# A change to a kernel

A Trainium2 kernel in Tile for eight cores. Each change is traced through the code before it is run; then its result is given, and at the end why.

## The inputs

From the reference program:

~~~python
kernel_name = 'mk_adaln_d2_jaxref_r8_a22627'
~~~

The reference program's inputs, by name, type and shape, before any split over the cores:

~~~text
L0_attn_x: bfloat16 [1, 2048, 128]
L0_attn_time_decay: bfloat16 [128, 1]
L0_attn_time_first: bfloat16 [128, 1]
L0_attn_time_mix: bfloat16 [1, 1, 128]
L0_attn_Wk: bfloat16 [128, 128]
L0_attn_Wv: bfloat16 [128, 128]
L0_attn_Wr: bfloat16 [128, 128]
L0_attn_Wo: bfloat16 [128, 128]
L0_ffn_Wg: bfloat16 [128, 8]
L0_ffn_bg: bfloat16 [8]
L0_ffn_W1: bfloat16 [8, 128, 512]
L0_ffn_b1: bfloat16 [8, 512]
L0_ffn_W2: bfloat16 [8, 512, 128]
L0_ffn_b2: bfloat16 [8, 128]
L0_ffn_Ws1: bfloat16 [1, 128, 512]
L0_ffn_bs1: bfloat16 [1, 512]
L0_ffn_Ws2: bfloat16 [1, 512, 128]
L0_ffn_bs2: bfloat16 [1, 128]
L0_c: bfloat16 [1, 128]
L0_wmod: bfloat16 [128, 768]
L1_attn_Wq: bfloat16 [128, 128]
L1_attn_bq: bfloat16 [128]
L1_attn_Wk: bfloat16 [128, 128]
L1_attn_bk: bfloat16 [128]
L1_attn_Wv: bfloat16 [128, 128]
L1_attn_bv: bfloat16 [128]
L1_ffn_router_w: bfloat16 [8, 128]
L1_ffn_wg: bfloat16 [8, 128, 512]
L1_ffn_wu: bfloat16 [8, 128, 512]
L1_ffn_wd: bfloat16 [8, 512, 128]
L1_c: bfloat16 [1, 128]
L1_wmod: bfloat16 [128, 768]
~~~

## The kernel

This version passes the check below. Parts that the changes do not touch are left out, as marked.

~~~python
import math
from contextlib import ExitStack
import ml_dtypes
import numpy as np
import concourse.bass as bass
from concourse import mybir
BF = mybir.dt.bfloat16
F32 = mybir.dt.float32
U32 = mybir.dt.uint32
I32 = mybir.dt.int32
A = mybir.AluOpType
AF = mybir.ActivationFunctionType
AX = mybir.AxisListType
ALL = [list(range(8))]
E60 = float(np.float32(math.exp(60.0)))
class Loom:
    LAT = 0.2
    def __init__(self, **pools):
        self.free, self.events, self.chains = {}, {}, []
        self.pools = {k: [0.0] * n for k, n in pools.items()}
    def add(self, gen, rank=0.0, at=0.0):
        item = [at, rank, gen, None]
        if self.advance(item):
            self.chains.append(item)
    def advance(self, item):
        while True:
            h = next(item[2], None)
            if h is None:
                return False
            if h[0] == "set":
                self.events[h[1]] = item[0]
            elif h[0] == "delay":
                item[0] += h[1]
            elif h[0] == "put":
                self.pools[h[1]] = sorted(self.pools[h[1]] + [item[0]] * h[2])
            elif h[0] == "spawn":
                self.add(h[1], item[1], item[0])
            else:
                item[3] = h
                return True
    def run(self):
        while self.chains:
            best = None
            for it in self.chains:
                at, rank, _, h = it
                if h[0] == "wait":
                    if h[1] not in self.events:
                        continue
                    key = -1e9
                elif h[0] == "get":
                    if len(self.pools[h[1]]) < h[2]:
                        continue
                    key = max(at, self.pools[h[1]][h[2] - 1]) + rank
                else:
                    f = self.free.get(h[0], 0.0)
                    key = max(at, f) + rank - 0.1 * max(0.0, f - at)
                if best is None or key < best[0]:
                    best = (key, it)
            assert best is not None, [(it[3]) for it in self.chains]
            it = best[1]
            h = it[3]
            if h[0] == "wait":
                it[0] = max(it[0], self.events[h[1]])
            elif h[0] == "get":
                it[0] = max(it[0], self.pools[h[1]][h[2] - 1])
                del self.pools[h[1]][: h[2]]
            else:
                t = max(it[0], self.free.get(h[0], 0.0)) + h[1]
                self.free[h[0]] = t
                it[0] = t + self.LAT
            if not self.advance(it):
                self.chains.remove(it)
def input_shard_spec():
    s = ("core_a", "core_b", "hbm")
    return {
        "L1_attn_Wq": (s, None),
        "L1_attn_bq": (s,),
        "L1_attn_Wk": (s, None),
        "L1_attn_bk": (s,),
        "L1_attn_Wv": (s, None),
        "L1_attn_bv": (s,),
    }
def kernel(tc, ins, outs):
    nc = tc.nc
    out = outs[0]
    V, S, G, T, SP = nc.vector, nc.scalar, nc.gpsimd, nc.tensor, nc.sync
# ... lines 87 to 107 left out
    def t_(shape, dt, name):
        return sb.tile(shape, dt, name=name)
    def big(shape, dt=F32):
        return ps.tile(shape, dt, name="big", bufs=2)
    def sm(shape, dt=F32):
        return ps.tile(shape, dt, name="sm", bufs=4)
    pid = SP.partition_id()
    X = t_([128, 3, 128], BF, "X")
    V.memset(X[:, 2, :], 0.0)
    xd = ins["L0_attn_x"]
    WA = t_([128, 4, 128], BF, "WA")
# ... lines 119 to 125 left out
    S.dma_start(out=cols[:, 0:1], in_=ins["L0_c"][0, :].rearrange("(p o) -> p o", o=1))
    S.dma_start(out=cols[:, 1:2], in_=ins["L1_c"][0, :].rearrange("(p o) -> p o", o=1))
    S.dma_start(out=wmod[:, 0, :], in_=ins["L0_wmod"][:, :])
    G.dma_start(out=cols[:, 4:5], in_=ins["L0_attn_time_mix"][0, 0, :].rearrange("(p o) -> p o", o=1))
    G.dma_start(out=cols[:, 2:3], in_=ins["L0_attn_time_decay"][:, :])
    S.dma_start(out=WA[:, 0, :], in_=ins["L0_attn_Wk"][:, :])
    S.dma_start(out=WA[:, 1, :], in_=ins["L0_attn_Wv"][:, :])
# ... lines 133 to 140 left out
    BG = t_([128, 8], BF, "BG")
# ... lines 142 to 160 left out
    WQ = t_([16, 4, 128], BF, "WQ")
# ... lines 162 to 171 left out
    BV = t_([128, 48], BF, "BV")
# ... lines 173 to 176 left out
    V.memset(ones[:], 1.0)
    ident = t_([128, 128], BF, "ident")
    G.affine_select(
        out=ident[:], in_=ones[:, 0:128], pattern=[[1, 128]], base=0, channel_multiplier=-1,
        compare_op=A.is_equal, fill=0.0,
    )
# ... lines 183 to 192 left out
    RW = [t_([39, 8, 128], BF, f"RW{t}") for t in range(2)]
# ... lines 194 to 196 left out
    rwT = t_([128, 8], BF, "rwT")
    iop = t_([128, 1], F32, "iop")
    kz = t_([128, 2], F32, "kz")
    sel_f = t_([128, 2], F32, "sel_f")
    zt = t_([128, 128], BF, "zt")
    tri = t_([128, 128], BF, "tri")
    triT = t_([128, 128], BF, "triT")
    Mp = t_([128, 16, 128], BF, "Mp")
    Vs = t_([128, 16, 2, 128], BF, "Vs")
    bqc_f = t_([128, 1], F32, "bqc_f")
    G.memset(stk[:], 0.0)
    G.iota(iop[:], pattern=[[0, 1]], base=0, channel_multiplier=1, allow_small_or_imprecise_dtypes=True)
    G.memset(zt[:], 0.0)
    G.affine_select(out=tri[:], in_=zt[:], pattern=[[-1, 128]], base=0, channel_multiplier=1,
                    compare_op=A.is_ge, fill=-1e30)
    G.affine_select(out=triT[:], in_=zt[:], pattern=[[1, 128]], base=0, channel_multiplier=-1,
# ... lines 213 to 217 left out
    identf = t_([41, 41], F32, "identf")
    G.tensor_copy(out=identf[:], in_=ident[0:41, 0:41])
    G.memset(ohb[:], 0.0)
    for t in range(2):
# ... lines 222 to 233 left out
    def modulation(l):
        c_, o_ = cols[:, l : l + 1], sc_f[:, l : l + 1]
        if l == 0:
            S.activation(th[:], cols[:, 0:2], AF.Tanh, scale=0.5)
            V.scalar_tensor_tensor(out=sc[:], in0=th[:], scalar=1.0, in1=cols[:, 0:2], op0=A.add, op1=A.mult)
            V.scalar_tensor_tensor(out=sc_f[:], in0=th[:], scalar=1.0, in1=cols[:, 0:2], op0=A.add, op1=A.mult)
        pm = sm([128, 6])
        for i in range(6):
            T.matmul(pm[:, i : i + 1], lhsT=wmod[:, l, i * 128 : (i + 1) * 128], rhs=sc[:, l : l + 1], start=True, stop=True)
        V.scalar_tensor_tensor(out=modT[:, 6 * l : 6 * l + 6], in0=pm[:], scalar=0.5, in1=addc[:], op0=A.mult, op1=A.add)
    def gates_pe(l):
        V.tensor_scalar(out=scb[:, l, :], in0=ones[:, 0:128], scalar1=sc_f[:, l : l + 1], scalar2=None, op0=A.mult)
        pg = sm([128, 2, 128])
        for i in range(2):
            T.matmul(pg[:, i, :], lhsT=scb[:, l, :], rhs=wmod[:, l, 256 + 384 * i : 384 + 384 * i], start=True, stop=True)
        return pg
    def gates(l, pg, i):
        v_, g_, o_ = pg[:, i, :], gs[:, 2 * l + i, :], gaB[:, 2 * l + i, :]
        V.tensor_scalar(out=g_, in0=v_, scalar1=0.0, scalar2=2.0, op0=A.is_ge, op1=A.mult)
        V.tensor_scalar(out=g_, in0=g_, scalar1=-1.0, scalar2=None, op0=A.add)
        V.scalar_tensor_tensor(out=o_, in0=v_, scalar=0.5, in1=g_, op0=A.mult, op1=A.mult)
        V.scalar_tensor_tensor(out=o_, in0=o_, scalar=0.25, in1=g_, op0=A.max, op1=A.mult)
    kkp = t_([128, 2, 2, 129], F32, "kk")
    V.memset(kkp[:, :, :, 0:1], 0.0)
# ... lines 258 to 266 left out
    def ln_stats(xt, n, act=False):
        st = wk.tile([128, 3, 6], F32, name="st")
        mv = wk.tile([128, 3, 2], F32, name="mv")
        rs = wk.tile([128, 3], F32, name="rs")
        for i in range(n):
            V.bn_stats(out=st[:, i, :], in_=xt[:, i, :])
            V.bn_aggr(out=mv[:, i, :], in_=st[:, i, :])
        V.tensor_scalar(out=rs[:, 0:n], in0=mv[:, 0:n, 1], scalar1=1e-5, scalar2=None, op0=A.add)
        if act:
            S.activation(rs[:, 0:n], rs[:, 0:n], AF.Ln)
            S.activation(rs[:, 0:n], rs[:, 0:n], AF.Exp, scale=-0.5)
        else:
            G.tensor_tensor(out=rs[:, 0:n], in0=rs[:, 0:n], in1=nhalf[:, 0:n], op=A.pow)
        xh = wk.tile([128, 3, 128], BF, name="xh")
        for i in range(n):
            V.tensor_scalar(out=xh[:, i, :], in0=xt[:, i, :], scalar1=mv[:, i, 0:1], scalar2=rs[:, i : i + 1],
                            op0=A.subtract, op1=A.mult)
        return xh
    def ln_T(xt, ci, si, out):
        xh = ln_stats(xt, 1)
        pt = sm([128, 128], BF)
        T.transpose(pt[:], xh[:, 0, :], ident[:])
        V.tensor_scalar(out=out, in0=pt[:], scalar1=modT[:, ci : ci + 1], scalar2=modT[:, si : si + 1],
                        op0=A.mult, op1=A.add)
    def warm(n):
        pd = big([128, 512])
        for _ in range(n):
            T.matmul(pd[:], lhsT=WTm[:, 0, :], rhs=WTm[:, 0:4, :].rearrange("p a b -> p (a b)"), start=True, stop=True)
    ET = mybir.EngineType
# ... lines 296 to 301 left out
    st = wk.tile([128, 3, 6], F32, name="st")
    mv = wk.tile([128, 3, 2], F32, name="mv")
    rs = wk.tile([128, 3], F32, name="rs")
    xh = wk.tile([128, 3, 128], BF, name="xh")
    def part(i0, i1, p):
        for i in range(i0, i1):
            V.bn_stats(out=st[0:p, i, :], in_=X[0:p, i, :])
            V.bn_aggr(out=mv[0:p, i, :], in_=st[0:p, i, :])
        V.tensor_scalar(out=rs[0:p, i0:i1], in0=mv[0:p, i0:i1, 1], scalar1=1e-5, scalar2=None, op0=A.add)
        S.activation(rs[0:p, i0:i1], rs[0:p, i0:i1], AF.Ln)
        S.activation(rs[0:p, i0:i1], rs[0:p, i0:i1], AF.Exp, scale=-0.5)
    def norm(i0, i1, p):
        for i in range(i0, i1):
            V.tensor_scalar(out=xh[0:p, i, :], in0=X[0:p, i, :], scalar1=mv[0:p, i, 0:1], scalar2=rs[0:p, i : i + 1],
                            op0=A.subtract, op1=A.mult)
    part(0, 2, 128)
    V.tensor_copy(out=mixc[:, 0:1], in_=cols[:, 4:5])
    V.tensor_scalar(out=mixc[:, 1:2], in0=cols[:, 4:5], scalar1=-1.0, scalar2=1.0, op0=A.mult, op1=A.add)
    part(2, 3, 2)
    S.activation(ntd[:], cols[:, 2:3], AF.Exp)
    V.tensor_scalar(out=ntd[:], in0=ntd[:], scalar1=-1.0, scalar2=None, op0=A.mult)
    pw = sm([128, 4, 128], BF)
    for i in range(4):
        T.transpose(pw[:, i, :], WA[:, i, :], ident[:])
    for k in range(2):
        S.activation(WTm[:, k::2, :], pw[:, 0:3, :], AF.Copy, scale=mixc[:, k : k + 1])
    S.activation(dec0[:, 1:129], jrow[:], AF.Exp, scale=ntd[:, 0:1])
    S.activation(uu[:], cols[:, 3:4], AF.Exp)
    x1 = t_([128, 2, 128], F32, "x1")
# ... lines 331 to 333 left out
    for i in range(2):
        T.transpose(pt[:, i, :], xh[:, i, :], ident[:])
    T.transpose(pt[:, 2, 0:2], xh[0:2, 2, :], ident[0:2, 0:2])
    hT = t_([128, 2, 129], BF, "hT0")
    V.tensor_scalar(out=hT[:, :, 1:129], in0=pt[:, 0:2, :], scalar1=modT[:, 1:2], scalar2=modT[:, 0:1],
                    op0=A.mult, op1=A.add)
    V.tensor_scalar(out=hT[:, :, 0], in0=pt[:, 2, 0:2], scalar1=modT[:, 1:2], scalar2=modT[:, 0:1],
                    op0=A.mult, op1=A.add)
    V.tensor_scalar(out=hT[:, 0, 0:1], in0=hT[:, 0, 0:1], scalar1=tab[:, 0:1], scalar2=None, op0=A.mult)
    kvr = []
    for i in range(3):
        p = sm([128, 2, 128])
        T.matmul(p[:], lhsT=WTm[:, 2 * i, :], rhs=hT[:, :, 1:129], start=True, stop=False)
        T.matmul(p[:], lhsT=WTm[:, 2 * i + 1, :], rhs=hT[:, :, 0:128], start=False, stop=True)
        kvr.append(p)
    warm(14)
    V.tensor_scalar(out=dcy[:, :, 1:129], in0=ones[:].rearrange("p (i f) -> p i f", i=2), scalar1=dec0[:, 1:2],
                    scalar2=None, op0=A.mult)
# ... lines 352 to 354 left out
    V.tensor_scalar(out=kk[:, 0], in0=kk[:, 0], scalar1=E60, scalar2=None, op0=A.min)
    V.tensor_tensor(out=kk[:, 1], in0=kk[:, 0], in1=kvr[1][:], op=A.mult)
# ... lines 357 to 359 left out
        V.tensor_tensor_scan(out=inc[:, k].rearrange("p i f -> p (i f)"), data0=dcy[:].rearrange("p i f -> p (i f)"),
                             data1=kkp[:, k].rearrange("p i f -> p (i f)"), initial=0.0, op0=A.mult, op1=A.add)
    V.tensor_copy(out=esend[:], in_=inc[:, :, :, 128])
    er = t_([128, 2, 128], F32, "er")
    S.activation(er[:], kvr[2][:], AF.Exp, scale=-1.0)
    eall = t_([128, 8, 4], F32, "eall")
    with tc.collective(replica_groups=ALL, shared_outs=[eall[:]], sems=1) as cc:
# ... lines 367 to 369 left out
    V.tensor_scalar(out=er[:], in0=er[:], scalar1=1e18, scalar2=1.0, op0=A.min, op1=A.add)
    loc = t_([128, 2, 2, 128], F32, "loc")
    for k in range(2):
        V.scalar_tensor_tensor(out=loc[:, k, :, :], in0=kk[:, k], scalar=uu[:, 0:1], in1=inc[:, k, :, 0:128],
                               op0=A.mult, op1=A.add)
    S.activation(er[:], er[:], AF.Ln)
    S.activation(er[:], er[:], AF.Exp, scale=-1.0)
    V.tensor_scalar(out=loc[:, 0, :, :], in0=loc[:, 0, :, :], scalar1=1e-9, scalar2=None, op0=A.add)
    decr = t_([128, 2, 128], F32, "decr")
    V.scalar_tensor_tensor(out=loc[:, 1, :, :], in0=loc[:, 1, :, :], scalar=1e-11, in1=er[:], op0=A.mult, op1=A.mult)
    V.scalar_tensor_tensor(out=decr[:], in0=dec0[:, 0:128].unsqueeze(1).to_broadcast([128, 2, 128]), scalar=1e-11,
                           in1=er[:], op0=A.mult, op1=A.mult)
    V.tensor_tensor(out=WoT[:], in0=pw[:, 3, :], in1=gaB[:, 0, :], op=A.mult)
    ev = t_([128, 2, 16], F32, "ev")
    V.tensor_copy(out=ev[:].rearrange("p k (i r) -> p k i r", i=2), in_=eall[:].rearrange("p r (k i) -> p k i r", k=2))
    cs = t_([128, 2, 16], F32, "cs")
    for k in range(2):
        V.tensor_tensor_scan(out=cs[:, k, :], data0=dec0[:, 128:129].to_broadcast([128, 16]), data1=ev[:, k, :],
                             initial=0.0, op0=A.mult, op1=A.add)
    cm = t_([128, 2, 2, 16], F32, "cm")
    V.tensor_tensor(out=cm[:], in0=cs[:].unsqueeze(2).to_broadcast([128, 2, 2, 16]),
                    in1=tab[:, 2:34].rearrange("p (i q) -> p i q", i=2).unsqueeze(1).to_broadcast([128, 2, 2, 16]), op=A.mult)
    car = t_([128, 2, 2], F32, "car")
    V.tensor_reduce(out=car[:], in_=cm[:], axis=AX.X, op=A.add)
    num = t_([128, 2, 128], F32, "num")
    den = t_([128, 2, 128], F32, "den")
    rw = t_([128, 2, 128], BF, "rw")
    po = sm([128, 2, 128])
    for i in range(2):
        V.scalar_tensor_tensor(out=den[:, i, :], in0=dec0[:, 0:128], scalar=car[:, 0, i : i + 1], in1=loc[:, 0, i, :],
                               op0=A.mult, op1=A.add)
        S.activation(den[:, i, :], den[:, i, :], AF.Ln, scale=1e-11)
        S.activation(den[:, i, :], den[:, i, :], AF.Exp, scale=-1.0)
    for i in range(2):
        V.scalar_tensor_tensor(out=num[:, i, :], in0=decr[:, i, :], scalar=car[:, 1, i : i + 1], in1=loc[:, 1, i, :],
                               op0=A.mult, op1=A.add)
    for i in range(2):
        V.tensor_tensor(out=rw[:, i, :], in0=num[:, i, :], in1=den[:, i, :], op=A.mult)
        T.matmul(po[:, i, :], lhsT=rw[:, i, :], rhs=WoT[:], start=True, stop=True)
    V.tensor_tensor(out=x1[:, 0, :], in0=po[:, 0, :], in1=X[:, 0, :], op=A.add)
    warm(14)
    x1_ins = V.tensor_tensor(out=x1[:, 1, :], in0=po[:, 1, :], in1=X[:, 1, :], op=A.add)
    WG = t_([128, 8, 512], BF, "WG")
    WU = t_([128, 8, 512], BF, "WU")
    WD = t_([128, 8, 4, 128], BF, "WD")
    V.tensor_copy(out=WG[:, 0, 0:1], in_=car[:, 0, 0:1])
# ... lines 416 to 427 left out
    for t in range(2):
        T.transpose(pt[:, t, :], xh[:, t, :], ident[:])
    gates(0, pg0, 1)
    V.tensor_scalar(out=h2T[:], in0=pt[:], scalar1=modT[:, 4:5], scalar2=modT[:, 3:4], op0=A.mult, op1=A.add)
# ... lines 432 to 438 left out
    HT = [t_([128, 8, 128], BF, f"HT{t}") for t in range(2)]
    h3T = t_([128, 2, 128], BF, "h3T")
    lm = Loom(sm=4, big=2, pT=4)
    def v(cost, name, **kw):
        yield "V", cost
        getattr(V, name)(**kw)
    def after(event, *gens):
        yield "wait", event
        for g in gens:
            yield from g
    def l0_logits():
# ... lines 450 to 452 left out
        for t in range(2):
            T.matmul(pl[:, t, :], lhsT=h2T[:, t, :], rhs=Wg[:], start=True, stop=False)
            T.matmul(pl[:, t, :], lhsT=ones[:, 0:128], rhs=BG[:], start=False, stop=True)
        yield from v(0.08, "tensor_copy", out=lg[:], in_=pl[:])
        yield "put", "sm", 1
        yield "V", 0.2
        for t in range(2):
            V.max(out=m8[:, t, :], in_=lg[:, t, :])
        yield "V", 0.2
        V.tensor_tensor(out=msk[:], in0=lg[:], in1=m8[:, :, 1:2].to_broadcast([128, 2, 8]), op=A.is_ge)
        V.tensor_tensor(out=lg[:], in0=lg[:], in1=m8[:, :, 0:1].to_broadcast([128, 2, 8]), op=A.subtract)
        yield "S", 0.11
        S.activation(lg[:], lg[:], AF.Tanh, scale=0.5)
        yield from v(0.08, "tensor_scalar", out=m8[:], in0=lg[:], scalar1=-1.0, scalar2=1.0, op0=A.mult, op1=A.add)
        yield from v(0.15, "reciprocal", out=m8[:], in_=m8[:])
        yield from v(0.08, "scalar_tensor_tensor", out=lg[:], in0=lg[:], scalar=1.0, in1=m8[:], op0=A.add, op1=A.mult)
        yield from v(0.08, "tensor_reduce", out=zz[:], in_=lg[:], axis=AX.X, op=A.add)
        yield from v(0.08, "reciprocal", out=zz[:], in_=zz[:])
        yield "V", 0.3
        V.tensor_tensor(out=lg[:], in0=lg[:], in1=msk[:], op=A.mult)
        V.tensor_tensor(out=gate[:, :, 0:8], in0=lg[:], in1=zz[:].unsqueeze(2).to_broadcast([128, 2, 8]), op=A.mult)
# ... lines 474 to 476 left out
    def l0_ups():
        for n in range(18):
            t, e = n // 9, (8, 0, 1, 2, 3, 4, 5, 6, 7)[n % 9]
            pool = "sm" if n % 3 == 2 else "big"
            yield "get", pool, 1
            yield "T", 0.55
            ph = (sm if pool == "sm" else big)([128, 4, 128])
            for c in range(4):
                T.matmul(ph[:, c, :], lhsT=W1[:, e, c::4], rhs=h2T[:, t, :], start=True, stop=False)
                T.matmul(ph[:, c, :], lhsT=B1[:, e, c::4], rhs=ones[:, 0:128], start=False, stop=True)
            yield "spawn", l0_mid(n, t, e, pool, ph)
            if n == 1:
                yield "spawn", l0_logits()
    def l0_mid(n, t, e, pool, ph):
        yield "S", 0.48
        gh = wk.tile([128, 4, 128], BF, name="gh", bufs=8)
        S.activation(gh[:], ph[:], AF.Gelu)
        yield "put", pool, 1
        if n == 17:
            yield "spawn", table("exp_and_others", "exp")
# ... lines 497 to 500 left out
        py = sm([128, 128])
# ... lines 502 to 508 left out
        else:
            V.scalar_tensor_tensor(out=acc[:, t, :], in0=py[:], scalar=gate[:, t, e : e + 1], in1=acc[:, t, :],
                                   op0=A.mult, op1=A.add)
        yield "put", "sm", 1
        yield "set", ("acc", t, e)
    def table(name, event):
        yield "S", 1.28
        S.preload_act_table_set(name)
        yield "set", event
    def l0_bias(t):
# ... lines 519 to 522 left out
        pgt = sm([8, 128], BF)
        T.transpose(pgt[:], gateb[:, t, 0:8], ident[:])
        gT = wk.tile([9, 128], BF, name="gT")
        yield "V", 0.2
        V.memset(gT[:], 1.0)
        V.tensor_copy(out=gT[0:8, :], in_=pgt[:])
        yield "put", "sm", 1
        yield "get", "sm", 1
        yield "T", 0.1
        pb2 = sm([128, 128])
        T.matmul(pb2[:], lhsT=gT[:], rhs=B2[:], start=True, stop=True)
        yield from v(0.2, "tensor_tensor", out=acc[:, t, :], in0=pb2[:], in1=acc[:, t, :], op=A.add)
        yield "put", "sm", 1
        yield "set", ("bias", t)
    def ln(x, out, a, b):
        st = wk.tile([128, 6], F32, name="lst")
        mv = wk.tile([128, 2], F32, name="lmv")
        rs = wk.tile([128, 1], F32, name="lrs")
        xn = wk.tile([128, 128], BF, name="lxh")
        yield from v(0.2, "bn_stats", out=st[:], in_=x)
        yield from v(0.07, "bn_aggr", out=mv[:], in_=st[:])
        yield from v(0.07, "tensor_scalar", out=rs[:], in0=mv[:, 1:2], scalar1=1e-5, scalar2=None, op0=A.add)
        yield "G", 0.5
# ... lines 546 to 549 left out
        pt = sm([128, 128], BF)
        T.transpose(pt[:], xn[:], ident[:])
        yield from v(0.25, "tensor_scalar", out=out, in0=pt[:], scalar1=modT[:, a : a + 1], scalar2=modT[:, b : b + 1],
                     op0=A.mult, op1=A.add)
        yield "put", "sm", 1
    def l0_tail(t):
        for e in range(8):
            yield "wait", ("acc", t, e)
        yield "wait", ("bias", t)
        yield "wait", "mod1"
        yield from v(0.2, "tensor_tensor", out=acc[:, t, :], in0=acc[:, t, :], in1=gaB[:, 1, :], op=A.mult)
# ... lines 561 to 567 left out
    def mod1():
        yield "get", "sm", 1
        yield "T", 0.1
        pm = sm([128, 6])
        for i in range(6):
            T.matmul(pm[:, i : i + 1], lhsT=wmod[:, 1, i * 128 : (i + 1) * 128], rhs=sc[:, 1:2], start=True, stop=True)
        yield from v(0.07, "scalar_tensor_tensor", out=modT[:, 6:12], in0=pm[:], scalar=0.5, in1=addc[:], op0=A.mult, op1=A.add)
        yield "put", "sm", 1
        yield "set", "mod1"
    def gates1():
        yield "wait", ("acc", 1, 0)
        yield "V", 0.2
        V.tensor_scalar(out=scb[:, 1, :], in0=ones[:, 0:128], scalar1=sc_f[:, 1:2], scalar2=None, op0=A.mult)
        yield "get", "sm", 1
        yield "T", 0.15
        pg = sm([128, 2, 128])
        for i in range(2):
            T.matmul(pg[:, i, :], lhsT=scb[:, 1, :], rhs=wmod[:, 1, 256 + 384 * i : 384 + 384 * i], start=True, stop=True)
        g_, o_ = gs[:, 2:4, :], gaB[:, 2:4, :]
        yield from v(0.35, "tensor_scalar", out=g_, in0=pg[:], scalar1=0.0, scalar2=2.0, op0=A.is_ge, op1=A.mult)
        yield from v(0.2, "tensor_scalar", out=g_, in0=g_, scalar1=-1.0, scalar2=None, op0=A.add)
        yield from v(0.35, "scalar_tensor_tensor", out=o_, in0=pg[:], scalar=0.5, in1=g_, op0=A.mult, op1=A.mult)
        yield "put", "sm", 1
        yield from v(0.35, "scalar_tensor_tensor", out=o_, in0=o_, scalar=0.25, in1=g_, op0=A.max, op1=A.mult)
        yield "set", "ga1"
        yield "G", 0.2
        G.tensor_copy(out=gaBb[:], in_=gaB[:, 3, :])
        for e in range(8):
            yield "G", 0.7
            G.tensor_tensor(out=WD[:, e], in0=WD[:, e], in1=gaBb[:].unsqueeze(1).to_broadcast([128, 4, 128]), op=A.mult)
        yield "set", "WD"
    def prep():
        yield "get", "sm", 1
        yield "T", 0.3
        pq = sm([128, 4, 16], BF)
        for i in range(3):
            T.transpose(pq[:, i, :], WQ[:, i, :], ident[0:16, 0:16])
        T.transpose(pq[:, 3, 0:8], WQ[0:8, 3, :], ident[0:8, 0:8])
        yield "V", 0.4
        for i in range(2):
            V.tensor_copy(
                out=stk[:, i, 0:64].rearrange("p (h x) -> p h x", h=2)[:, :, 0:8],
                in_=pq[:, i, :].rearrange("p (h d) -> p h d", h=2),
            )
        V.tensor_copy(out=wvT[:].rearrange("p (a b) -> p a b", a=3)[:, 0:2, :], in_=pq[:, 1::-1, :])
        V.tensor_copy(out=wvT[:, 32:48], in_=pq[:, 2, :])
        V.tensor_copy(out=rwT[:], in_=pq[:, 3, 0:8])
        yield "put", "sm", 1
        yield "V", 0.6
        for h in range(2):
            V.tensor_scalar(out=kz[:, h : h + 1], in0=iop[:], scalar1=float(32 * h + 8), scalar2=None, op0=A.is_equal)
        V.tensor_scalar(out=sel_f[:, 0:1], in0=iop[:], scalar1=7.5, scalar2=None, op0=A.is_lt)
        V.tensor_scalar(out=sel_f[:, 1:2], in0=iop[:], scalar1=31.5, scalar2=None, op0=A.is_gt)
        V.scalar_tensor_tensor(out=sel_f[:, 1:2], in0=iop[:], scalar=39.5, in1=sel_f[:, 1:2], op0=A.is_lt, op1=A.mult)
        V.tensor_copy(out=bqc_f[:], in_=bqc[:])
        yield "set", "prep"
    RS8 = 1.0 / math.sqrt(8.0)
    SHIFT = 72.0 / RS8
    WINDOW = 148.0 / RS8
    NLB = 64
    Qs = t_([128, 2048], BF, "Qs")
    Qm = t_([128, 2048], BF, "Qm")
    Ks = t_([128, 2, 2048], BF, "Ks")
    LB = t_([128, 16, 2], F32, "LB")
    nm = t_([128, 16, 2], F32, "nm")
    sq = t_([128, 2, 8, 32], F32, "sq")
    n2 = t_([128, 2, 8, 4], F32, "n2")
    kmx = t_([128, 2, 2], F32, "kmx")
    up = t_([128, 2, 8, 2], F32, "up")
    cmx = t_([128, 2, 4], BF, "cmx")
    mx = t_([1, 2, 4], F32, "mx")
    fl = [t_([1, 1], I32, f"fl{t}") for t in range(2)]
    ob = t_([41, 16, 128], F32, "ob")
    att = t_([128, 16, 16], F32, "att")
    AT = [t_([128, 8, 16], F32, f"AT{t}") for t in range(2)]
    def put_m(src, i0, n):
        for h in range(2):
            V.tensor_copy(out=Mp[:, i0 : i0 + n, 8 + 32 * h], in_=src[:, :, h])
    def put_stack(g, what, p):
        sl = slice(512 * g, 512 * g + 512)
        act = lm.free.get("S", 0) <= lm.free.get("V", 0) + 0.3 if g < 2 else lm.free.get("S", 0) + 1.5 < lm.free.get("V", 0)
        yield ("S", 0.57) if act else ("V", 0.66)
        if what == 2:
            if act:
                S.activation(Qs[:, sl], p[:], AF.Identity, bias=bqc_f[:, 0:1])
            else:
                V.tensor_scalar(out=Qs[:, sl], in0=p[:], scalar1=bqc_f[:, 0:1], scalar2=None, op0=A.add)
        else:
            o, a, b = Ks[:, what, sl], sel_f[:, what : what + 1], kz[:, what : what + 1]
            if act:
                S.activation(o, p[:], AF.Identity, bias=b, scale=a)
            else:
                V.tensor_scalar(out=o, in0=p[:], scalar1=a, scalar2=b, op0=A.mult, op1=A.add)
    def project(g, w):
        yield "wait", "prep"
        yield "wait", ("HT", g // 2)
        yield "get", "sm", 1
        yield "T", 0.23
        p = sm([128, 512])
        T.matmul(p[:], lhsT=stk[:, w, :],
                 rhs=HT[g // 2][:].rearrange("p r f -> p (r f)")[:, 512 * (g % 2) : 512 * (g % 2) + 512], start=True, stop=True)
        for what in ((2,), (0, 1))[w]:
            yield from put_stack(g, what, p)
            yield "set", ("st", g, what)
        yield "put", "sm", 1
    def tokens(t):
        yield "wait", "prep"
        yield "wait", ("HT", t)
        yield "get", "sm", 1
        yield "T", 0.8
        pv_ = sm([128, 8, 48])
        for j in range(8):
            T.matmul(pv_[:, j, :], lhsT=HT[t][:, j, :], rhs=wvT[:], start=True, stop=False)
            T.matmul(pv_[:, j, :], lhsT=ones[:, 0:128], rhs=BV[:], start=False, stop=True)
        act = lm.free.get("S", 0) <= lm.free.get("V", 0)
        yield "S", 0.31
        S.activation(sq[:, t], pv_[:, :, 0:32], AF.Square)
        yield "spawn", sizes(t)
        yield "V", 0.2
        for h in range(2):
            V.tensor_copy(out=Vs[:, 8 * t : 8 * t + 8, h, 32 * h : 32 * h + 8], in_=pv_[:, :, 32 + 8 * h : 40 + 8 * h])
        yield "put", "sm", 1
        yield "set", ("V", t)
    def sizes(t):
        yield from v(0.33, "tensor_reduce", out=n2[:, t], in_=sq[:, t].rearrange("p j (x d) -> p j x d", x=4), axis=AX.X, op=A.add)
        yield from v(0.07, "tensor_reduce", out=kmx[:, t, :], in_=n2[:, t, :, 0:2].rearrange("p j h -> p h j"), axis=AX.X, op=A.max)
        if t:
            yield from v(0.07, "tensor_tensor", out=kmx[:, 1, :], in0=kmx[:, 0, :], in1=kmx[:, 1, :], op=A.max)
        yield from v(0.07, "tensor_scalar", out=cmx[:, t, 0:2], in0=kmx[:, t, :], scalar1=1.05, scalar2=None, op0=A.mult)
        yield "set", ("n2", t)
    def bounds(t, h):
        yield "wait", ("st", 0, h)
        yield "wait", ("st", 2 * t, 2)
        yield "wait", ("st", 2 * t + 1, 2)
        yield "get", "sm", 1
        yield "T", 0.55
        lb = sm([128, 8, NLB])
        for j in range(8):
            i = 8 * t + j
            T.matmul(lb[:, j, :], lhsT=Qs[:, 128 * i : 128 * i + 128], rhs=Ks[:, h, 0:NLB], start=True, stop=True)
        i0 = 1 - t
        yield from v(0.55, "tensor_reduce", out=LB[:, 8 * t + i0 : 8 * t + 8, h], in_=lb[:, i0:8, :], axis=AX.X, op=A.max)
        yield "put", "sm", 1
        yield "set", ("LB", t, h)
    def first():
        for h in range(2):
            yield "wait", ("st", 0, h)
        yield "wait", ("st", 0, 2)
        yield "get", "sm", 1
        yield "T", 0.4
        lb = sm([128, 2, 128])
        for h in range(2):
            T.matmul(lb[:, h, :], lhsT=Qs[:, 0:128], rhs=Ks[:, h, 0:128], start=True, stop=False)
            T.matmul(lb[:, h, :], lhsT=ident[:], rhs=tri[:], start=False, stop=True)
        yield from v(0.33, "tensor_reduce", out=LB[:, 0, :], in_=lb[:], axis=AX.X, op=A.max)
        yield "put", "sm", 1
        yield "set", "first"
    def shift(t):
        for h in range(2):
            yield "wait", ("LB", t, h)
        if t == 0:
            yield "wait", "first"
        i0, n = 8 * t + 1 - t, 7 + t
        yield "spawn", check(t)
        yield "V", 0.07 if t else 0.14
        if t == 0:
            V.tensor_scalar(out=nm[:, 0, :], in0=LB[:, 0, :], scalar1=-1.0, scalar2=None, op0=A.mult)
        V.tensor_scalar(out=nm[:, i0 : i0 + n, :], in0=LB[:, i0 : i0 + n, :], scalar1=-1.0, scalar2=-SHIFT, op0=A.mult, op1=A.add)
        yield "V", 0.14
        put_m(nm[:, 8 * t : 8 * t + 8, :], 8 * t, 8)
        for g in (2 * t, 2 * t + 1):
            yield "get", "sm", 1
            yield "T", 0.28
            pmt = sm([128, 512], BF)
            for j in range(4):
                T.transpose(pmt[:, 128 * j : 128 * j + 128], Mp[:, 4 * g + j, :], ident[:])
            sl = slice(512 * g, 512 * g + 512)
            yield from v(0.34, "tensor_tensor", out=Qm[:, sl], in0=pmt[:], in1=Qs[:, sl], op=A.add)
            yield "put", "sm", 1
        yield "set", ("Qm", t)
    def check(t):
        i0 = 1 - t
        yield "wait", ("n2", t)
        u_ = up[:, t, i0:8, :]
        yield from v(0.07, "tensor_scalar", out=u_, in0=LB[:, 8 * t + i0 : 8 * t + 8, :], scalar1=WINDOW, scalar2=1e-10,
                     op0=A.add, op1=A.max)
        yield from v(0.07, "tensor_tensor", out=u_, in0=u_, in1=u_, op=A.mult)
        yield from v(0.13, "reciprocal", out=u_, in_=u_)
        yield from v(0.07, "tensor_tensor", out=u_, in0=u_, in1=n2[:, t, i0:8, 2:4], op=A.mult)
        yield from v(0.07, "tensor_reduce", out=cmx[:, t, 2:4], in_=u_.rearrange("p j h -> p h j"), axis=AX.X, op=A.max)
        yield "get", "sm", 1
        yield "T", 0.2
        pc = sm([1, 4, 128], BF)
        for k in range(4):
            T.transpose(pc[:, k, :], cmx[:, t, k : k + 1], ident[:])
        yield from v(0.6, "tensor_reduce", out=mx[:, t, :], in_=pc[:], axis=AX.X, op=A.max)
        yield "put", "sm", 1
        yield from v(0.07, "tensor_tensor", out=mx[:, t, 0:2], in0=mx[:, t, 0:2], in1=mx[:, t, 2:4], op=A.mult)
        yield from v(0.07, "tensor_reduce", out=mx[:, t, 0:1], in_=mx[:, t, 0:2], axis=AX.X, op=A.max)
        yield from v(0.07, "tensor_scalar", out=fl[t][:], in0=mx[:, t, 0:1], scalar1=1.0, scalar2=None, op0=A.is_gt)
        yield "wait", ("Qm", t)
        for g in range(2 * t + 2):
            for h in range(2):
                yield "wait", ("st", g, h)
        if t:
            yield "wait", ("go", 1, 3)
        yield "get", "sm", 1
        yield "T", 1.3
        settle(t)
        lm.free["V"] = max(lm.free["V"], lm.free["T"])
        yield "put", "sm", 1
        yield "set", ("ok", t)
    def settle(t):
        rv = nc.values_load(fl[t][0:1, 0:1], engines=[ET.PE, ET.DVE], min_val=0, max_val=1)
        with tc.If(rv > 0, preferred_fallthrough_block=False):
            true_max(t, sm([128, 512]))
    def true_max(t, s1):
        i0 = 8 * t + 1 - t
        n = 8 * t + 8 - i0
        tm = wk.tile([128, 8, 2], F32, name="tm")
        for i in range(i0, i0 + n):
            nch = i // 4 + 1
            pmx = wk.tile([128, 2, 4], F32, name="pmx")
            for h in range(2):
                for ch in range(nch):
                    w = min(512, 128 * (i + 1) - 512 * ch)
                    last = ch == nch - 1
                    T.matmul(s1[:, 0:w], lhsT=Qs[:, 128 * i : 128 * i + 128],
                             rhs=Ks[:, h, 512 * ch : 512 * ch + w], start=True, stop=not last)
                    if last:
                        T.matmul(s1[:, w - 128 : w], lhsT=ident[:], rhs=tri[:], start=False, stop=True)
                    V.tensor_reduce(out=pmx[:, h, ch : ch + 1], in_=s1[:, 0:w], axis=AX.X, op=A.max)
            V.tensor_reduce(out=tm[:, i - i0, :], in_=pmx[:, :, 0:nch], axis=AX.X, op=A.max)
        V.tensor_scalar(out=tm[:, 0:n, :], in0=tm[:, 0:n, :], scalar1=-1.0, scalar2=None, op0=A.mult)
        put_m(tm[:, 0:n, :], i0, n)
        pmt = s1[:, 0:256].bitcast(BF)
        for g in (2 * t, 2 * t + 1):
            for j in range(4):
                T.transpose(pmt[:, 128 * j : 128 * j + 128], Mp[:, 4 * g + j, :], ident[:])
            sl = slice(512 * g, 512 * g + 512)
            V.tensor_tensor(out=Qm[:, sl], in0=pmt[:], in1=Qs[:, sl], op=A.add)
    def attend():
        for g in range(4):
            yield "wait", ("ok", g // 2)
            yield "get", "sm", 1
            po = sm([128, 4, 128])
            js = list(range(4 * g + 4))
            if g < 2:
                js = js[4 * g :] + js[: 4 * g]
            yield "spawn", weigh(g, js, po)
            for k, j in enumerate(js):
                d = max(0, j - 4 * g)
                q0 = 128 * d
                diag = j >= 4 * g
                yield "get", "big", 1
                yield "T", 2 * 0.22 * (4 - d) / 4 + 0.13 * diag
                st_ = big([128, 2, 512])
                for h in range(2):
                    T.matmul(st_[:, h, q0:512], lhsT=Ks[:, h, 128 * j : 128 * j + 128],
                             rhs=Qm[:, 512 * g + q0 : 512 * g + 512], start=True, stop=not diag)
                if diag:
                    for h in range(2):
                        T.matmul(st_[:, h, q0 : q0 + 128], lhsT=ident[:], rhs=triT[:], start=False, stop=True)
                yield "spawn", expo(g, j, st_, q0)
                yield "set", ("go", g, k)
    pTs = {}
    def expo(g, j, st_, q0):
        yield "get", "pT", 1
        yield "S", 0.05 + 0.85 * (512 - q0) / 512
        pT = wk.tile([128, 2, 512], BF, name="pT", bufs=4)
        S.activation(pT[:, :, q0:512], st_[:, :, q0:512], AF.Exp, scale=RS8)
        yield "put", "big", 1
        pTs[g, j] = pT
        yield "set", ("p", g, j)
        if (g, j) == (3, 15):
            yield "spawn", table("silu_and_others", "silu")
    def weigh(g, js, po):
        yield "wait", ("V", g // 2)
        for k, j in enumerate(js):
            d = max(0, j - 4 * g)
            q0 = 128 * d
            yield "wait", ("p", g, j)
            yield "T", 2 * (0.22 * (4 - d) / 4 + 0.01)
            pT = pTs.pop((g, j))
            for h in range(2):
                T.matmul(po[:].rearrange("p q f -> p (q f)")[:, q0:512], lhsT=Vs[:, j, h, :], rhs=pT[:, h, q0:512],
                         start=(k == 0 and h == 0), stop=(k == 4 * g + 3 and h == 1))
            yield "put", "pT", 1
        n = 2 if g == 3 else 4
        for q in range(0, 4, n):
            yield "spawn", finish_att(g, q, n, po)
    def finish_att(g, q, n, po):
        i = 4 * g + q
        yield from v(0.07 + 0.14 * n, "tensor_copy", out=ob[:, i : i + n, :], in_=po[0:41, q : q + n, :])
        if q + n == 4:
            yield "put", "sm", 1
        yield "get", "sm", 1
        yield "T", 0.15 * n
        tf = sm([128, 4, 64])
        for k in range(n):
            T.transpose(tf[:, k, 0:41], ob[:, i + k, :], identf[:])
        w = tf[:].rearrange("p q (h x) -> p q h x", h=2)[:, 0:n]
        rl = wk.tile([128, 4, 2, 1], F32, name="rl")
        yield from v(0.1, "reciprocal", out=rl[:, 0:n], in_=w[:, :, :, 8:9])
        yield from v(0.14, "tensor_tensor", out=att[:, i : i + n, :].rearrange("p q (h d) -> p q h d", h=2),
                     in0=w[:, :, :, 0:8], in1=rl[:, 0:n].to_broadcast([128, n, 2, 8]), op=A.mult)
        yield "put", "sm", 1
        yield "set", ("att", g, q)
    def exchange_att(t):
        for g in (2 * t, 2 * t + 1):
            for q in (0, 2) if g == 3 else (0,):
                yield "wait", ("att", g, q)
        with tc.collective(replica_groups=ALL, shared_outs=[AT[t][:]], sems=1) as cc:
            n_inc = cc.remote_dma_broadcast_einops(
                AT[t][:], att[:, 8 * t : 8 * t + 8, :], remote_sem=cc.sems[0], rearrange="R p S f -> S p R f")
            cc.wait_inc(cc.sems[0], n_inc, acquire=[AT[t][:]])
        yield "delay", 1.3
        yield from enter_moe(t)
# ... lines 886 to 896 left out
    YA = [t_([128, 8, 128], BF, f"YA{t}") for t in range(2)]
# ... lines 898 to 905 left out
    def enter_moe(t):
# ... lines 907 to 916 left out
        m4 = wk.tile([128, 8], F32, name="m4")
        m5 = wk.tile([128, 8], F32, name="m5")
        ee = wk.tile([128, 8], F32, name="ee")
        jc = wk.tile([128, 8], F32, name="jc")
        s2 = wk.tile([128, 1], F32, name="s2")
        wq = wk.tile([128, 2], F32, name="wq")
        rr = wk.tile([128, 2], F32, name="rr")
        P3 = wk.tile([128, 2, 3], BF, name="P3")
        W3 = wk.tile([128, 2, 3, 8], BF, name="W3")
        yield from v(0.07, "max", out=m4[:], in_=pl[:])
        def picks():
            yield "V", 0.26
            for s in range(2):
                V.tensor_scalar(out=oh[:, t, s, :], in0=pl[:], scalar1=m4[:, s : s + 1], scalar2=None, op0=A.is_equal)
            yield "put", "sm", 1
            yield "set", ("picks", t)
            yield "V", 0.09
            V.tensor_copy(out=ohb[:, t, :, 0:24].rearrange("p s (a b) -> p s a b", a=3),
                          in_=oh[:, t, :, :].unsqueeze(2).to_broadcast([128, 2, 3, 8]))
        yield from v(0.13, "tensor_scalar", out=ee[:], in0=m4[:], scalar1=m4[:, 0:1], scalar2=None, op0=A.subtract)
        yield "spawn", picks()
        yield "S", 0.11
        S.activation(ee[:], ee[:], AF.Tanh, scale=0.5)
        yield from v(0.07, "tensor_scalar", out=m5[:], in0=ee[:], scalar1=-1.0, scalar2=1.0, op0=A.mult, op1=A.add)
        yield from v(0.12, "reciprocal", out=m5[:], in_=m5[:])
# ... lines 942 to 947 left out
        V.tensor_scalar(out=P3[:, :, 0], in0=wq[:], scalar1=-1.0, scalar2=None, op0=A.add)
        V.tensor_scalar(out=ws[:, t, :], in0=ee[:, 0:2], scalar1=s2[:, 0:1], scalar2=None, op0=A.mult)
        yield "V", 0.14
        V.scalar_tensor_tensor(out=rr[:], in0=wq[:], scalar=-1.0, in1=P3[:, :, 0], op0=A.add, op1=A.subtract)
        V.scalar_tensor_tensor(out=P3[:, :, 1], in0=wq[:], scalar=-1.0, in1=P3[:, :, 0], op0=A.add, op1=A.subtract)
# ... lines 953 to 955 left out
        V.tensor_tensor(out=W3[:], in0=oh[:, t, :, :].unsqueeze(2).to_broadcast([128, 2, 3, 8]),
                        in1=P3[:].unsqueeze(3).to_broadcast([128, 2, 3, 8]), op=A.mult)
        def columns():
            yield from v(0.07, "tensor_scalar", out=ohb[:, t, :, 32:35], in0=P3[:], scalar1=-1.0, scalar2=None, op0=A.mult)
            yield "get", "sm", 1
            yield "T", 0.15
            poh = sm([35, 2, 128], BF)
            for s in range(2):
                T.transpose(poh[:, s, :], ohb[:, t, s, 0:35], ident[:])
            yield from v(0.2, "tensor_copy", out=ohT[0:35, t, :, :], in_=poh[:])
            yield "put", "sm", 1
            yield "set", ("ohT", t)
        yield "get", "sm", 1
        yield "T", 0.15
        pwt = sm([24, 128])
        for s in range(2):
            T.matmul(pwt[:], lhsT=W3[:, s].rearrange("p a b -> p (a b)"), rhs=ident[:], start=(s == 0), stop=(s == 1))
        wsnd = wk.tile([24, 128], BF, name="wsnd")
        yield from v(0.2, "tensor_copy", out=wsnd[:], in_=pwt[:])
        with tc.collective(replica_groups=ALL, shared_outs=[RW[t][0:24]], sems=1) as cc:
            n_inc = cc.remote_dma_broadcast_einops(RW[t][0:24], wsnd[:], remote_sem=cc.sems[0], repeat="R p f -> S p R f")
            cc.wait_inc(cc.sems[0], n_inc, acquire=[RW[t][0:24]])
        yield "put", "sm", 1
        yield "spawn", columns()
        yield "delay", 1.5
# ... lines 981 to 984 left out
    def ups():
        yield "wait", ("p", 3, 14)
        yield "get", "big", 2
        yy.extend(big([128, 8, 128]) for t in range(2))
        yield "wait", "WD"
        for n in range(16):
# ... lines 991 to 1004 left out
    def mid(n, pg):
# ... lines 1006 to 1008 left out
        sg = wk.tile([128, 4, 128], BF, name="sg", bufs=4)
        S.activation(sg[:], pg[:], AF.Silu)
        yield "put", "sm", 1
        yield "wait", ("pu", n)
        if lm.free["S"] + 0.5 < lm.free.get("V", 0):
            yield "S", 0.48
            ub = wk.tile([128, 4, 128], BF, name="ub16", bufs=4)
            S.activation(ub[:], pus.pop(n)[:], AF.Copy)
            yield "put", "sm", 1
            yield from v(0.34, "tensor_tensor", out=hh[:, e, t, :, :], in0=ub[:], in1=sg[:], op=A.mult)
        else:
            yield from v(0.6, "tensor_tensor", out=hh[:, e, t, :, :], in0=pus.pop(n)[:], in1=sg[:], op=A.mult)
            yield "put", "sm", 1
        yield "T", 0.28
        for c in range(4):
# ... lines 1024 to 1028 left out
    def evac(t, e):
        if lm.free["S"] < lm.free["V"]:
            yield "S", 0.48
            S.activation(ysb[:, t, e : e + 4, :], yy[t][:, e : e + 4, :], AF.Copy)
        else:
            yield from v(0.6, "tensor_copy", out=ysb[:, t, e : e + 4, :], in_=yy[t][:, e : e + 4, :])
        yield "set", ("y", t, e)
    def ranks(i, h):
        yield "wait", ("ohT", i)
        yield "wait", ("RW", h)
        for s in range(2):
            for c in range(2):
                yield "get", "sm", 1
                yield "T", 0.23
                pr = sm([128, 512])
                T.matmul(pr[:], lhsT=ohT[:, i, s, :],
                         rhs=RW[h][:].rearrange("p r f -> p (r f)")[:, 512 * c : 512 * c + 512], start=True, stop=True)
                yield "spawn", count(i, h, s, c, pr)
    def count(i, h, s, c, pr):
        k = c if h == 0 else 3 - c
        if (h == 1 and c == 0) or (h == 0 and i == 1):
            yield "S", 0.57
            jk = wk.tile([128, 512], BF, name="jka")
            S.activation(jk[:], pr[:], AF.Sign, accum_out=cnt[:, i, s, k : k + 1])
        else:
            jk = wk.tile([128, 512], BF, name="jkv")
            yield from v(0.6, "scalar_tensor_tensor", out=jk[:], in0=pr[:], scalar=0.0,
                         in1=ones[:, 0:1].to_broadcast([128, 512]), op0=A.is_gt, op1=A.mult, accum_out=cnt[:, i, s, k : k + 1])
        yield "put", "sm", 1
        yield "set", ("cnt", i, h, s, c)
    def combine(t):
# ... lines 1060 to 1064 left out
        if t == 0:
            yield from v(0.07, "tensor_reduce", out=c4[:, t], in_=cnt[:, t, :, 0:3], axis=AX.X, op=A.add)
            yield from v(0.07, "scalar_tensor_tensor", out=r_, in0=c4[:, t, :], scalar=2.0, in1=cnt[:, t, :, 3], op0=A.mult, op1=A.add)
        else:
            yield from v(0.07, "tensor_reduce", out=c4[:, t], in_=cnt[:, t], axis=AX.X, op=A.add)
            yield from v(0.07, "tensor_tensor", out=r_, in0=c4[:, t, :], in1=cnt[:, t, :, 2], op=A.add)
        yield from v(0.07, "scalar_tensor_tensor", out=r_, in0=r_, scalar=(127.5, -896.5)[t], in1=ws[:, t, :], op0=A.is_lt, op1=A.mult)
        yield from v(0.13, "tensor_scalar", out=gw[:, t, :], in0=oh[:, t, 0, :], scalar1=rk[:, t, 0:1], scalar2=None, op0=A.mult)
        yield from v(0.13, "scalar_tensor_tensor", out=gwb[:, t, :], in0=oh[:, t, 1, :], scalar=rk[:, t, 1:2], in1=gw[:, t, :],
                     op0=A.mult, op1=A.add)
        yield "get", "sm", 1
        py = sm([128, 128])
        for e0 in range(0, 8, 4):
            yield "V", 0.35
            V.tensor_tensor(out=Dg[:, t, e0 : e0 + 4, :], in0=ident[:].unsqueeze(1).to_broadcast([128, 4, 128]),
                            in1=gwb[:, t, e0 : e0 + 4].unsqueeze(2).to_broadcast([128, 4, 128]), op=A.mult)
        for e0 in range(0, 8, 4):
# ... lines 1082 to 1089 left out
        (SP, S)[t].dma_start(out=ov[:, t], in_=YA[t][:])
        yield "put", "sm", 1
    lm.add(l0_ups(), 0.0)
    for t in range(2):
# ... lines 1094 to 1120 left out
~~~

## The check

Each version is built for the chip and then run in the instruction-level simulator with its race detector on. The run must end, and the outputs must be finite and agree with the reference within bounds. A version can fail by a data race, a semaphore race, a deadlock, NaN or inf, wrong values, a read of memory that it has not written, or a refusal by the build. The simulator fills memory that was never written with NaN and refuses most reads of bytes that still belong to an earlier tile. Tile gives a tile its slot at its first write; tiles of one tag take their slots in the order in which the code first writes them, while other ready work may be reordered; a deadlock over slots is found when the kernel is built.

## Change 1, to the kernel above

~~~diff
--- before.py
+++ after.py
@@ -613,12 +613,10 @@
         V.tensor_copy(out=wvT[:, 32:48], in_=pq[:, 2, :])
         V.tensor_copy(out=rwT[:], in_=pq[:, 3, 0:8])
         yield "put", "sm", 1
-        yield "V", 0.6
+        yield "V", 0.4
         for h in range(2):
             V.tensor_scalar(out=kz[:, h : h + 1], in0=iop[:], scalar1=float(32 * h + 8), scalar2=None, op0=A.is_equal)
-        V.tensor_scalar(out=sel_f[:, 0:1], in0=iop[:], scalar1=7.5, scalar2=None, op0=A.is_lt)
-        V.tensor_scalar(out=sel_f[:, 1:2], in0=iop[:], scalar1=31.5, scalar2=None, op0=A.is_gt)
-        V.scalar_tensor_tensor(out=sel_f[:, 1:2], in0=iop[:], scalar=39.5, in1=sel_f[:, 1:2], op0=A.is_lt, op1=A.mult)
+        V.tensor_tensor(out=kz[:, 0:1], in0=kz[:, 0:1], in1=kz[:, 1:2], op=A.add)
         V.tensor_copy(out=bqc_f[:], in_=bqc[:])
         yield "set", "prep"
     RS8 = 1.0 / math.sqrt(8.0)
@@ -627,7 +625,7 @@
     NLB = 64
     Qs = t_([128, 2048], BF, "Qs")
     Qm = t_([128, 2048], BF, "Qm")
-    Ks = t_([128, 2, 2048], BF, "Ks")
+    Ks = t_([128, 2048], BF, "Ks")
     LB = t_([128, 16, 2], F32, "LB")
     nm = t_([128, 16, 2], F32, "nm")
     sq = t_([128, 2, 8, 32], F32, "sq")
@@ -640,6 +638,8 @@
     ob = t_([41, 16, 128], F32, "ob")
     att = t_([128, 16, 16], F32, "att")
     AT = [t_([128, 8, 16], F32, f"AT{t}") for t in range(2)]
+    def R(h):
+        return slice(32 * h, 32 * h + 32)
     def put_m(src, i0, n):
         for h in range(2):
             V.tensor_copy(out=Mp[:, i0 : i0 + n, 8 + 32 * h], in_=src[:, :, h])
@@ -653,11 +653,10 @@
             else:
                 V.tensor_scalar(out=Qs[:, sl], in0=p[:], scalar1=bqc_f[:, 0:1], scalar2=None, op0=A.add)
         else:
-            o, a, b = Ks[:, what, sl], sel_f[:, what : what + 1], kz[:, what : what + 1]
             if act:
-                S.activation(o, p[:], AF.Identity, bias=b, scale=a)
+                S.activation(Ks[:, sl], p[:], AF.Identity, bias=kz[:, 0:1])
             else:
-                V.tensor_scalar(out=o, in0=p[:], scalar1=a, scalar2=b, op0=A.mult, op1=A.add)
+                V.tensor_scalar(out=Ks[:, sl], in0=p[:], scalar1=kz[:, 0:1], scalar2=None, op0=A.add)
     def project(g, w):
         yield "wait", "prep"
         yield "wait", ("HT", g // 2)
@@ -666,7 +665,7 @@
         p = sm([128, 512])
         T.matmul(p[:], lhsT=stk[:, w, :],
                  rhs=HT[g // 2][:].rearrange("p r f -> p (r f)")[:, 512 * (g % 2) : 512 * (g % 2) + 512], start=True, stop=True)
-        for what in ((2,), (0, 1))[w]:
+        for what in ((2,), (0,))[w]:
             yield from put_stack(g, what, p)
             yield "set", ("st", g, what)
         yield "put", "sm", 1
@@ -696,7 +695,7 @@
         yield from v(0.07, "tensor_scalar", out=cmx[:, t, 0:2], in0=kmx[:, t, :], scalar1=1.05, scalar2=None, op0=A.mult)
         yield "set", ("n2", t)
     def bounds(t, h):
-        yield "wait", ("st", 0, h)
+        yield "wait", ("st", 0, 0)
         yield "wait", ("st", 2 * t, 2)
         yield "wait", ("st", 2 * t + 1, 2)
         yield "get", "sm", 1
@@ -704,20 +703,19 @@
         lb = sm([128, 8, NLB])
         for j in range(8):
             i = 8 * t + j
-            T.matmul(lb[:, j, :], lhsT=Qs[:, 128 * i : 128 * i + 128], rhs=Ks[:, h, 0:NLB], start=True, stop=True)
+            T.matmul(lb[:, j, :], lhsT=Qs[R(h), 128 * i : 128 * i + 128], rhs=Ks[R(h), 0:NLB], start=True, stop=True)
         i0 = 1 - t
         yield from v(0.55, "tensor_reduce", out=LB[:, 8 * t + i0 : 8 * t + 8, h], in_=lb[:, i0:8, :], axis=AX.X, op=A.max)
         yield "put", "sm", 1
         yield "set", ("LB", t, h)
     def first():
-        for h in range(2):
-            yield "wait", ("st", 0, h)
+        yield "wait", ("st", 0, 0)
         yield "wait", ("st", 0, 2)
         yield "get", "sm", 1
         yield "T", 0.4
         lb = sm([128, 2, 128])
         for h in range(2):
-            T.matmul(lb[:, h, :], lhsT=Qs[:, 0:128], rhs=Ks[:, h, 0:128], start=True, stop=False)
+            T.matmul(lb[:, h, :], lhsT=Qs[R(h), 0:128], rhs=Ks[R(h), 0:128], start=True, stop=False)
             T.matmul(lb[:, h, :], lhsT=ident[:], rhs=tri[:], start=False, stop=True)
         yield from v(0.33, "tensor_reduce", out=LB[:, 0, :], in_=lb[:], axis=AX.X, op=A.max)
         yield "put", "sm", 1
@@ -767,8 +765,7 @@
         yield from v(0.07, "tensor_scalar", out=fl[t][:], in0=mx[:, t, 0:1], scalar1=1.0, scalar2=None, op0=A.is_gt)
         yield "wait", ("Qm", t)
         for g in range(2 * t + 2):
-            for h in range(2):
-                yield "wait", ("st", g, h)
+            yield "wait", ("st", g, 0)
         if t:
             yield "wait", ("go", 1, 3)
         yield "get", "sm", 1
@@ -792,8 +789,8 @@
                 for ch in range(nch):
                     w = min(512, 128 * (i + 1) - 512 * ch)
                     last = ch == nch - 1
-                    T.matmul(s1[:, 0:w], lhsT=Qs[:, 128 * i : 128 * i + 128],
-                             rhs=Ks[:, h, 512 * ch : 512 * ch + w], start=True, stop=not last)
+                    T.matmul(s1[:, 0:w], lhsT=Qs[R(h), 128 * i : 128 * i + 128],
+                             rhs=Ks[R(h), 512 * ch : 512 * ch + w], start=True, stop=not last)
                     if last:
                         T.matmul(s1[:, w - 128 : w], lhsT=ident[:], rhs=tri[:], start=False, stop=True)
                     V.tensor_reduce(out=pmx[:, h, ch : ch + 1], in_=s1[:, 0:w], axis=AX.X, op=A.max)
@@ -820,11 +817,11 @@
                 q0 = 128 * d
                 diag = j >= 4 * g
                 yield "get", "big", 1
-                yield "T", 2 * 0.22 * (4 - d) / 4 + 0.13 * diag
+                yield "T", 0.1 + 0.22 * (4 - d) / 4 + 0.2 * diag
                 st_ = big([128, 2, 512])
                 for h in range(2):
-                    T.matmul(st_[:, h, q0:512], lhsT=Ks[:, h, 128 * j : 128 * j + 128],
-                             rhs=Qm[:, 512 * g + q0 : 512 * g + 512], start=True, stop=not diag)
+                    T.matmul(st_[:, h, q0:512], lhsT=Ks[R(h), 128 * j : 128 * j + 128],
+                             rhs=Qm[R(h), 512 * g + q0 : 512 * g + 512], start=True, stop=not diag)
                 if diag:
                     for h in range(2):
                         T.matmul(st_[:, h, q0 : q0 + 128], lhsT=ident[:], rhs=triT[:], start=False, stop=True)
~~~

### Trace

Step 1. The hunks in order.
- prep: V cost 0.6 becomes 0.4. The three `sel_f` writes go, and `kz[:, 0:1]` becomes `kz[:, 0:1] + kz[:, 1:2]`.
- `Ks` shrinks from [128, 2, 2048] to [128, 2048] BF.
- New helper `R(h)`, the slice 32h to 32h+32.
- put_stack: one write of `Ks[:, sl]` with bias `kz[:, 0:1]` and no mask.
- project: `what` runs over (2,) or (0,), so ("st", g, 1) is no longer set.
- bounds, first, check: waits move to ("st", g, 0).
- bounds, first, true_max, attend: operands become `Qs[R(h)]`, `Ks[R(h)]`, `Qm[R(h)]`, K=32. PSUM tags `sm` and `big` and their shapes stay.
- attend: the T cost estimate changes.

Step 2. Who writes kz before the add? The loop runs h=0 (compare with 8.0) and h=1 (compare with 40.0), writing both columns from `iop`, which the iota fills. Column 0 is then one at partitions 8 and 40. The in-place add is a [128,1] fp32 operation with inputs starting at partition 0, so both are in one quadrant. Tile orders these V accesses through `kz`. The last setter, `yield "set", "prep"`, still follows the add, so project's readers are traced after it.

Step 3. Is the unmasked K right? `stk` is memset to 0 and prep writes `stk[:, i, 0:64]` viewed as (h x), columns 0:8 of each 32. With w=1 the product `p` has head 0 on partitions 0..7, head 1 on 32..39 and zero elsewhere. Adding kz gives Ks rows 0..7 = K0, row 8 = 1, rows 32..39 = K1, row 40 = 1. Formerly plane h held the K rows of head h and a one at row 32h+8; `R(0)` = 0..31 and `R(1)` = 32..63 contain exactly those rows, and every row dropped from a contraction was zero in the old plane.

Step 4. Does the other operand match? put_m writes `Mp[..., 8 + 32 * h]`, transposed to rows 8 and 40 of Qm, then added to Qs. For h=1 the slice 32..63 contributes q1·k1 plus row 40 times 1; row 8, with head 0's shift, is outside. In the old form the zero at row 8 of plane 1 excluded it. The same sums result. Rows other than those in Ks are zeros, written by `Ks[:, sl]` over all 128 partitions, so they are not NaN.

Step 5. Operand legality. For h=1, lhsT and rhs both start at partition 32, with K=32, M=128 and N at most 512, all BF. The Trainium skill's tensor engine page gives row tiles at 0/32/64/96, picked by the start partition, and 32 is among them. Output starts at partition 0 with 128 columns. The activation takes a [128,1] fp32 bias and PSUM input; tensor_scalar takes one pointer scalar and `scalar2=None`. Both are legal.

Step 6. Can row tiles 0 and 1 write one PSUM bank at once? The Trainium skill's PSUM page says that two TensorE writes from different row tiles of one tiling mode into one bank and quadrant collide, so each site needs checking.
- attend: `st_ = big([128, 2, 512])` is 4 KiB, two banks. h=0 is in the first 2 KiB and h=1 in the second. The adjacent row-tile matmuls hit different banks.
- bounds: one call has one h; all 8 matmuls into `lb` [128,8,64], 2048 bytes, use the same row tile. The other h has its own `sm` tile and bank.
- true_max: both heads use `s1`, but a `V.tensor_reduce` reads it after each chunk and the next matmul overwrites what was read, so a wait through V separates them.

Step 7. first() is the remaining site: `lb` [128,2,128] is 1 KiB, one bank, with h=0 and h=1 both in it. Order: K=32 rows 0..31 into columns 0..127; then `lhsT=ident[:], rhs=tri[:]`, K=128, same columns; then K=32 rows 32..63 into columns 128..255; then ident again. Does anything separate the two 32-row tiles? The K=128 matmul between them occupies all four row groups, sharing group 0 with the first and group 1 with the third. The concurrency the tensor engine page describes is between distinct row groups, and matmuls start and complete in program order. The narrow pair is therefore never adjacent, and each adjacent pair overlaps in row groups. That closes the overlap, though this is the one bank that takes both row tiles without a trip through V.

Step 8. Accumulation bits in first and attend. In first, h=1's `start=True` clears the bank's bits after h=0's group has finished with `stop=True`; h=0 is not added to again. In attend on a diagonal with d=3, q0=384: h=0 start into bank A, h=1 start into bank B, then triT adds into A and B at columns 384..511. Each bank has one open group, so bits set by the K=32 write remain for the add. At g=0 with d=0 the start covers 0..511 and the add 0..127; off the diagonal `stop=not diag` closes it.

Step 9. Events. Every printed waiter on ("st", *, 1) is rewritten: bounds to ("st", 0, 0), first likewise, check to `("st", g, 0)`. Qs waits on index 2 stay. For check(1), g runs 0..3 and project sets each g with w=1. The chain registrations in lines 1094–1120 are not printed; the printed sets suffice for the printed `"st"` waits.

Step 10. Slots. project still gets one `sm` and puts one, now after one stack write. Near the end, could `yield "get", "big", 2` in ups take both slots before attend's j=15? It waits on ("p", 3, 14). attend's own time after matmul 14 does not exceed expo 14's start, and its get needs only the slot freed by expo 13, so its key is the earlier one unless ranks reverse it. Cheaper T estimates off the diagonal bring attend forward. Then j=15 holds a slot until expo 15 puts it, and ups waits.

Step 11. Leftovers. `sel_f` is still created, with no printed write or read, so it needs no slot in the printed code. `R` is a new function name; the other printed R's are inside rearrange strings. `Ks` loses 4096 bytes per partition, so space only shrinks. combine, enter_moe, l0_bias, l0_logits, l0_mid, l0_tail, mid and ups are partly unprinted and decide nothing here.

Step 12. Weighing. Values match by steps 3 and 4, and no printed `"st"` wait lacks a setter. The riskiest new access is first()'s second head, row tile 1 in the bank that row tile 0 wrote; the line `T.matmul(lb[:, h, :], lhsT=ident[:], rhs=tri[:], start=False, stop=True)` stands between them over all row groups. In attend the separate banks of `big([128, 2, 512])` close it. The forecast is that the version passes, with a bank conflict in first as the residual risk.

Verdict before the run: it passes the check (chance of passing: 80 in 100).

### Result

The version failed with a data race.

~~~text
concourse.bass_interp.WorkerRaceCondition: Worker process crashed during simulation: 1 (exit code 1), 2 (exit code 1), 3 (exit code 1), 4 (exit code 1), 5 (exit code 1), 6 (exit code 1), 7 (exit code 1), 8 (exit code 1)
Worker 1 raised bass_rust.PsumBankConflict: PSUM bank conflict (core 0): PE WRITE(sm_878) and the earlier PE WRITE(sm_878) both use PSUM bank 3, partitions 0-31, and nothing orders them: the earlier instruction is PE instruction #590 and engine PE is only synchronized with PE instructions through #584. PSUM collision: two Tensor Engine matmuls from different row tiles (stationary operands at SBUF partitions 0 and 32, tiling mode 32x128) write the same PSUM bank quadrant (partitions 0-127 and 0-127) without ordering. The PE array runs different row tiles of one tiling mode concurrently; on trn2 [cut]
Prior Instruction I-879 :  PE Matmult out=[dt.float32@sm_878_set:[[256, 128], [1, 128]]] in=[dt.bfloat16@Ks_438_set:[[2048, 32], [1, 128]], dt.bfloat16@Qs_436_set:[[2048, 32], [1, 128]]] start_tensor_calc=True stop_tensor_calc=False tile_size=(32, 128) tile_position=(0, 0) ldweights=False  layer=timed_kernel
Current Instruction I-881 :  PE Matmult out=[dt.float32@sm_878_set+128:[[256, 128], [1, 128]]] in=[dt.bfloat16@Ks_438_set+65536:[[2048, 32], [1, 128]], dt.bfloat16@Qs_436_set+65536:[[2048, 32], [1, 128]]] start_tensor_calc=True stop_tensor_calc=False tile_size=(32, 128) tile_position=(32, 0) ldweights=False  layer=timed_kernel
Prior Instruction Traceback:
File "kernel.py", line 1114, in kernel
lm.run()
File "kernel.py", line 71, in run
if not self.advance(it):
File "kernel.py", line 27, in advance
h = next(item[2], None)
File "kernel.py", line 718, in first
T.matmul(lb[:, h, :], lhsT=Qs
~~~

## Why change 1 failed

Another version passed the same check. Against the failing version:

~~~diff
--- before.py
+++ after.py
@@ -711,14 +711,14 @@
     def first():
         yield "wait", ("st", 0, 0)
         yield "wait", ("st", 0, 2)
-        yield "get", "sm", 1
+        yield "get", "big", 1
         yield "T", 0.4
-        lb = sm([128, 2, 128])
+        lb = big([128, 2, 512])
         for h in range(2):
-            T.matmul(lb[:, h, :], lhsT=Qs[R(h), 0:128], rhs=Ks[R(h), 0:128], start=True, stop=False)
-            T.matmul(lb[:, h, :], lhsT=ident[:], rhs=tri[:], start=False, stop=True)
-        yield from v(0.33, "tensor_reduce", out=LB[:, 0, :], in_=lb[:], axis=AX.X, op=A.max)
-        yield "put", "sm", 1
+            T.matmul(lb[:, h, 0:128], lhsT=Qs[R(h), 0:128], rhs=Ks[R(h), 0:128], start=True, stop=False)
+            T.matmul(lb[:, h, 0:128], lhsT=ident[:], rhs=tri[:], start=False, stop=True)
+        yield from v(0.33, "tensor_reduce", out=LB[:, 0, :], in_=lb[:, :, 0:128], axis=AX.X, op=A.max)
+        yield "put", "big", 1
         yield "set", "first"
     def shift(t):
         for h in range(2):
~~~

In `first`, `lb = sm([128, 2, 128])` holds both heads in 1 KiB, one PSUM bank. The change turns the two score matmuls into K=32 operands: `Qs[R(h), 0:128]` and `Ks[R(h), 0:128]` start at partition 0 for h=0 and at 32 for h=1, so they are row tiles (0, 0) and (32, 0) of tiling mode 32x128. The message names exactly these: I-879 writes `sm_878` at offset 0, I-881 at +128, both in bank 3, with PE known complete only through #584 while the earlier write is #590. The `ident`/`tri` matmul between them carries no wait, and TensorE queue order alone is not accepted as ordering between row tiles.

The deciding rule is in the message and in the Trainium skill's PSUM page: different row tiles of one tiling mode may not write one bank and quadrant at the same time, and software must synchronise them.

The repair's `lb = big([128, 2, 512])` gives each head 2048 bytes, its own bank; `lb[:, h, 0:128]` and the `big` get and put follow from it. That removes the shared bank, a cure.

On a chip, such an overlap raises a collision error or gives wrong sums. Whether the full-array matmul between the two would in fact keep them apart is not run.

The trace in hindsight. Step 7 went wrong. It found the right bank and the right pair, then closed them with "The narrow pair is therefore never adjacent, and each adjacent pair overlaps in row groups." It assumed that a K=128 matmul in between orders the two narrow ones. It also leaned on "matmuls start and complete in program order", although the PSUM page demands synchronisation between row tiles, and the Tile notes say that two TensorE instructions get queue order only, enough "except across row tiles", with the advice to give each row tile its own PSUM tile. Under that rule the printed `lb = sm([128, 2, 128])` with `R(h)` operands was already decisive: nothing but TensorE touches `lb` between the two heads.

Step 6's contrast was sound: true_max has a V reduce between heads, attend has two banks, bounds one row tile per tile. Step 12 repeated the false closure.

To carry over. When a matmul is cut to partition slices starting at 0 and 32, check that outputs of different row tiles of one tiling mode either lie in different PSUM banks or quadrants, or have a real wait or an explicit drain between them; another matmul in between is queue order, not a wait.
